# A change to a kernel

A Trainium2 kernel in raw Bass. Each change is traced through the code before it is run; then its result is given, and at the end why.

## The inputs

From the reference program:

~~~python
kernel_name = 'mk_gnn_preln_d4_gnn_r8_d1b04e'
~~~

The reference program's inputs, by name, type and shape:

~~~text
x: float32 [6250, 96]
src: int32 [206250]
dst: int32 [206250]
edge_attr_32: float32 [206250, 32]
edge_attr_96: float32 [206250, 96]
L0_gnn_W1: float32 [96, 192]
L0_gnn_b1: float32 [192]
L0_gnn_W2: float32 [192, 96]
L0_gnn_b2: float32 [96]
L0_gnn_eps: float32 [1]
L1_gnn_We: float32 [32, 96]
L1_gnn_be: float32 [96]
L1_gnn_W1: float32 [96, 96]
L1_gnn_b1: float32 [96]
L1_gnn_W2: float32 [96, 96]
L1_gnn_b2: float32 [96]
L1_gnn_gamma: float32 [96]
L1_gnn_beta: float32 [96]
L2_gnn_W_in: float32 [96, 96]
L2_gnn_b_in: float32 [96]
L2_gnn_gcn_W: float32 [3, 96, 96]
L2_gnn_gcn_b: float32 [3, 96]
L2_gnn_W_out: float32 [96, 96]
L2_gnn_b_out: float32 [96]
L3_gnn_W: float32 [3, 96, 96]
L3_gnn_att_src: float32 [3, 4, 24]
L3_gnn_att_dst: float32 [3, 4, 24]
L3_gnn_bias: float32 [3, 96]
~~~

## The kernel

This version passes the check below. Parts that the changes do not touch are left out, as marked.

~~~python
import concourse.bass as bass
from concourse import mybir
from contextlib import ExitStack
def gnn_kernel(nc, x, src, dst, edge_attr_32, edge_attr_96, L0_W1, L0_b1, L0_W2, L0_b2, L0_eps,
               L1_We, L1_be, L1_W1, L1_b1, L1_W2, L1_b2, L1_gamma, L1_beta,
               L2_W_in, L2_b_in, L2_gcn_W, L2_gcn_b, L2_W_out, L2_b_out,
               L3_W, L3_att_src, L3_att_dst, L3_bias, out):
    f32, i32, bf16, f16 = mybir.dt.float32, mybir.dt.int32, mybir.dt.bfloat16, mybir.dt.float16
    ALU, ACT, AX = mybir.AluOpType, mybir.ActivationFunctionType, mybir.AxisListType
    DVE, PE, SP, ACTE = (mybir.EngineType.DVE, mybir.EngineType.PE, mybir.EngineType.SP,
                         mybir.EngineType.Activation)
    ds = bass.ds
    P = 128
    N, D = x.shape
    E = src.shape[0]
    DE = edge_attr_32.shape[1]
    LAYERS, HEADS, C = L3_att_src.shape
    WT = D + HEADS
    NB = -(-N // P)
    Q = 4
# ... lines 21 to 24 left out
    U = 8
    BT = P // HEADS
    TILES = -(-(-(-E // P) + NB) // BT) * BT
    STEPS = -(-TILES // P) * P
    GROUPS = TILES // U
    ITERS = GROUPS // 2
    UN = 4
    ROUNDS = GROUPS // UN
    BATCHES = TILES // BT
    BG = BT // U
# ... lines 35 to 47 left out
    RING = 10
    ROWS_OF_STRIP = 2
    STRIPS = -(-NB // ROWS_OF_STRIP)
    SORTED = -(-EF // P) * P
    PAIR_STEPS = 2 * STRIPS
    assert BATCHES % 2 == 0 and GROUPS % UN == 0 and UN == BG == 4 and STEPS <= 4 * 512 and 0 < REM < P
# ... lines 54 to 56 left out
    with ctx:
        def sb(name, shape, dt=f32):
            return ctx.enter_context(nc.sbuf_tensor("sb_" + name, shape, dt))
        def sem(name):
            return ctx.enter_context(nc.semaphore(name))
# ... lines 62 to 68 left out
        X = sb("X", [P, NBP, D])
        H = sb("H", [P, NBP, D])
        ACC = sb("ACC", [P, NBP, WT])
        CUT = sb("CUT", [P, BATCHES, P + 1], bf16)
        FORE = sb("FORE", [P, BATCHES, P + HEADS], bf16)
        AFT = sb("AFT", [P, BATCHES, P], bf16)
        JOIN = sb("JOIN", [1, BATCHES])
        IDX = sb("IDX", [P, STEPS], i32)
        REL = sb("REL", [P, STEPS], bf16)
        OUT = sb("OUT", [P, STEPS], bf16)
        EB = sb("EB", [65, STEPS], i32)
        HOT = sb("HOT", [P, 8, U, P])
        G = sb("G", [P, 8, U, WT])
        EA = sb("EA", [P, 2, U * D])
# ... lines 83 to 89 stand in the diff
        iota_row = sb("iota_row", [P, P])
        iota_col = sb("iota_col", [P, 1])
        ident = sb("ident", [P, P])
        ones = sb("ones", [P, P])
        WTS = sb("WTS", [D, 14, D])
        WE = sb("WE", [P, P // DE, D])
        ROWS = sb("ROWS", [P, 7 + 4 * LAYERS, D])
        BCOL = sb("BCOL", [D, 3])
        DD = sb("DD", [P, NBP, HEADS])
        DDP = sb("DDP", [P, NBP, PARTS, HEADS], bf16)
        dinv = sb("dinv", [P, NBP])
        stat = sb("stat", [P, 2, NBP])
        epsp = sb("epsp", [P, 1])
        valid = sb("valid", [P, 1])
        plan = sb("plan", [P, 8])
        fronts_of = sb("fronts_of", [P, NBP])
        block_starts = DD[:, :, 0]
        tiles_i = sb("tiles_i", [P, 3], i32)
        row_i = sb("row_i", [P, KC], i32)
        H_flat = H[:, :, :].rearrange("p b d -> p (b d)")
        ACC_flat = ACC[:, :, :].rearrange("p b d -> p (b d)")
        G_flat = G[:, :, :, :].rearrange("p s k d -> p (s k d)")
        HOT_flat = HOT[:, :, :, :].rearrange("p s k n -> p (s k n)")
# ... lines 113 to 116 left out
        zb, zT, hid = (a.rearrange("p (q a) -> p q a", q=2) for a in (
            HOT_flat[:, 7 * U * P:8 * U * P], EA_flat[:, 0:1024], G_flat[:, 8 * U * WT - 1024:8 * U * WT]))
        assert 4 * STEPS + P // BT * P <= 8 * U * P
        ring = G_flat[:, 0:RING * ROWS_OF_STRIP * WIDE // 2].bitcast(f16)\
                     .rearrange("p (r s n) -> p r s n", r=RING, s=ROWS_OF_STRIP)
        row_parts = HOT_flat[:, 0:NB * PARTS * D // 2].bitcast(bf16).rearrange("p (s t d) -> p s t d", s=NB, t=PARTS)
# ... lines 123 to 130 left out
        keys = [G_flat[:, spare:spare + SORTED], HOT_flat[:, 3 * STEPS:3 * STEPS + SORTED]]
        src_k, place, alone, low = (a[:, 0:SORTED] for a in (H_flat, H_flat[:, 2 * STEPS:], ACC_flat, ACC_flat[:, STEPS:]))
        slot_of, tally, mark = keys[0].bitcast(i32), keys[1][:, 0:SORTED // 2].bitcast(f16), ACC_flat[:, 0:SORTED]
        assert SORTED <= STEPS and spare + SORTED <= 8 * U * WT
        win_i = [H_flat[:, n * STEPS:(n + 1) * STEPS].bitcast(i32) for n in range(2)]
        win_f = [H_flat[:, 2 * STEPS:3 * STEPS], G_flat[:, 0:STEPS]]
        ind = dabs = ACC_flat[:, 0:STEPS]
# ... lines 138 to 143 stand in the diff
        by_tile16 = HOT_flat[:, 2 * STEPS:3 * STEPS].bitcast(bf16)[:, 0:TILES].rearrange("p (b t) -> p b t", t=BT)
        lane_of = HOT_flat[:, 4 * STEPS:4 * STEPS + P // BT * P].rearrange("p (q l) -> p q l", l=P)
        iota_k = HOT_flat[:, 3 * STEPS:4 * STEPS]
        dst_i = HOT_flat[0:EP, 0:EF].bitcast(i32)
        dst_block = HOT_flat[0:EP, EF:2 * EF].bitcast(bf16)[:, 0:EF]
        upper = HOT_flat[0:NB, 2 * EF:2 * EF + P][:, 0:NB]
        step_of = HOT_flat[0:NB, 2 * EF + P:2 * EF + 2 * P][:, 0:NB]
        edge_dv = HOT_flat[0:NB, 2 * EF + 2 * P:2 * EF + 3 * P]
        cnt = HOT_flat[:, 2 * EF + 3 * P:2 * EF + 3 * P + NB + 1]
        assert 2 * EF + 4 * P <= 3 * STEPS and NB < P
        less = ACC_flat[0:EP, 0:EF].bitcast(bf16)[:, 0:EF]
        ACCF = ACC[:, :, 0:D]
        SB3 = SB[:, :].rearrange("p (t h) -> p t h", h=HEADS)
        heads = EA_flat[:, 0:2 * P].bitcast(i32)
# ... lines 158 to 163 stand in the diff
        R_GCNB, R_GATB, R_ASRC, R_ADST = 7, 7 + LAYERS, 7 + 2 * LAYERS, 7 + 3 * LAYERS
        W_L0A, W_L0B, W_L0C, W_L0D, W_L11, W_L12, W_IN, W_GCN, W_OUT = 0, 1, 2, 3, 4, 5, 6, 7, 10
        W_GAT = 11
        TURNED = [W_IN, W_GCN, W_GCN + 1, W_GCN + 2, W_OUT]
        x_in, dst_in, const_in, weights_in = sem("x_in"), sem("dst_in"), sem("const_in"), sem("weights_in")
        src_in, places_in, zeros_ready, zeroed = sem("src_in"), sem("places_in"), sem("zeros_ready"), sem("zeroed")
        slots_ready, scattered = sem("slots_ready"), [sem(f"scattered{n}") for n in range(4)]
        parts_ready = sem("parts_ready")
        iota_done, consts_done = sem("iota_done"), sem("consts_done")
        setup_operand, setup_product = sem("setup_operand"), sem("setup_product")
        plan_ready = sem("plan_ready")
        rows_in, windows_in = sem("rows_in"), sem("windows_in")
        chain = sem("chain")
        var_ready, root_ready = sem("var_ready"), sem("root_ready")
        table_ready, table_stored = sem("table_ready"), sem("table_stored")
# ... lines 179 to 190 stand in the diff
        NAMES += [f"strip_in{n}" for n in range(RING)] + [f"tile_in{n}" for n in range(UN)]
        SEM = {n: sem(n) for n in NAMES}
# ... lines 193 to 203 stand in the diff
        spread = {n: NG for n in ("sums_made", "sums_added", "sums_taken", "front_built")}
        spread |= {"virtual_made": 1, "virtual_ready": 1, "strip_read": NG * STRIPS}
        spread |= {f"strip_in{s}": 16 * (FIRST_STRIPS[s] + NG // 2 * PAIR_STEPS // RING) for s in range(RING)}
        attrs = {"attr_in0": ITERS * U * 16, "attr_in1": ITERS * U * 16, "rows_ready": GROUPS}
        dense = {n: NG for n in ("prepared", "staged", "flipped", "lifted", "made", "taken")}
        MOVES = {
            "sum_attr": segment | tiles,
            "sum_relu": gather | segment | attrs | {"ea_flipped": GROUPS, "ea_lifted": GROUPS,
                                                    "ea_product": 2 * GROUPS, "summed": 2 * GROUPS},
            "spread": spread,
            "attend": segment | {"idx_ready": BATCHES, "rows_ready": GROUPS, "lane_step": LANE_STEPS * BATCHES,
                                 "lane_ask": LANE_ASKS * BATCHES, "lane_reply": LANE_ASKS * BATCHES,
                                 "exponent": 2 * BATCHES, "exp_made": 2 * BATCHES}
                      | {n: GROUPS for n in ("hot_read", "st_ready", "d_product", "d_copied")},
# ... lines 218 to 225 left out
        PLAN = [("L0", "sum_attr"), ("L0sum", "spread"), ("L0mlp", "mlp2"), ("L1", "sum_relu"),
# ... lines 227 to 240 left out
        GATHERED = {name: [sem(f"gathered{slot}_{name}") for slot in range(UN if kind != "attend" else 8)]
                    for name, kind in PLAN if "idx_ready" in MOVES[kind]}
        class Stage:
            def __init__(self, name):
                n = [a for a, _ in PLAN].index(name)
                self.base = {s: START.get(s, 0) + sum(MOVES[k].get(s, 0) for _, k in PLAN[:n]) for s in NAMES}
                self.gathered = GATHERED.get(name)
                self.end = {s: self.base[s] + MOVES[PLAN[n][1]].get(s, 0) for s in NAMES}
        def freed(t, slots):
            return t.base["seg_done"] - slots
# ... lines 251 to 258 left out
        def strip_count(t, pair, q):
            slot = (STRIPS + q) % RING
# ... lines 261 to 264 left out
        def _(sp):
            for to, of in ((src_rows, src), (dst_rows, dst)):
                sp.dma_start(to[0:ET - 1, :], of[0:(ET - 1) * P].rearrange("(r e) -> r e", e=P)).then_inc(rows_in, 16)
            sp.dma_start(src_rows[ET - 1:ET, :], src[E - P:E].unsqueeze(0)).then_inc(rows_in, 16)
            sp.dma_start(dst_rows[ET - 1:ET, P - REM:P], dst[E - REM:E].unsqueeze(0)).then_inc(rows_in, 16)
# ... lines 270 to 300 left out
            def store_table(to, of):
                tables[0] += 1
                sp.wait_ge(table_ready, tables[0])
                sp.dma_start(to.rearrange("(b p) d -> p b d", p=P), of).then_inc(table_stored, 16)
            def store_groups(t, to, of):
                by_block = to.rearrange("(b p) d -> p b d", p=P)
                with sp.Fori(0, NG) as g:
                    sp.wait_ge(SEM["taken"], g + (t.base["taken"] + 1))
                    sp.dma_start(by_block[:, ds(Q * g, Q), :], of[:, ds(Q * g, Q), :]).then_inc(table_stored, 16)
            def load_attrs(t, attr, width, freed):
                at, name = t.base[freed], SEM[freed]
                for half in range(2):
                    e = firsts(half * U, U, SP)
                    for n in range(U):
                        sp.dma_start(EA[:, half, n * width:(n + 1) * width],
                                     attr[ds(e[n], P), :]).then_inc(SEM[f"attr_in{half}"], 16)
                with sp.Fori(1, ITERS) as it:
                    e = firsts(2 * U * it, 2 * U, SP)
                    for half in range(2):
                        sp.wait_ge(name, 2 * it + (at + half - 1))
                        for n in range(U):
                            sp.dma_start(EA[:, half, n * width:(n + 1) * width],
                                         attr[ds(e[half * U + n], P), :]).then_inc(SEM[f"attr_in{half}"], 16)
            def load_tiles(t, attr):
                with sp.Fori(0, ROUNDS) as it:
                    for half in range(2):
                        e = firsts(UN * U * it + 2 * U * half, 2 * U, SP)
                        for j in range(2 * half, 2 * half + 2):
                            sp.wait_ge(SEM["seg_done"], UN * it + (freed(t, UN) + j + 1))
# ... lines 330 to 332 left out
            def load_strips(t):
# ... lines 334 to 339 left out
                with sp.Fori(0, NG // 2) as pair:
                    for q in range(PAIR_STEPS):
                        slot, k = (STRIPS + q) % RING, q % STRIPS
                        n = min(ROWS_OF_STRIP, NB - ROWS_OF_STRIP * k)
                        sp.wait_ge(SEM["strip_read"], PAIR_STEPS * pair + (t.base["strip_read"] + STRIPS + q + 1 - RING))
                        sp.dma_start(ring[:, slot, 0:n, :], counts[ds(2 * pair + q // STRIPS, 1), :,
                                                                   ROWS_OF_STRIP * k:ROWS_OF_STRIP * k + n, :].squeeze(0))\
                          .then_inc(SEM[f"strip_in{slot}"], 16)
            sp.wait_ge(table_ready, 1)
            load_tiles(Stage("L0"), edge_attr_96)
            sp.wait_ge(SEM["seg_done"], Stage("L0").end["seg_done"])
# ... lines 351 to 367 left out
        def _(pool):
# ... lines 369 to 374 left out
            nc.gpsimd.iota(place.bitcast(i32), [[1, SORTED]], base=1, channel_multiplier=LOCAL).then_inc(places_in, 1)
# ... lines 376 to 385 left out
            def row_of(to, index, rows, landed):
                pool.indirect_dma_start(to, None, rows, bass.IndirectOffsetOnAxis(ap=index, axis=0)).then_inc(landed, 16)
            def sums_of(t):
                with pool.Fori(0, ROUNDS) as it:
                    for pair in range(UN // 2):
                        pool.wait_ge(SEM["idx_ready"], UN // 2 * it + (t.base["idx_ready"] + pair + 1))
                        pool.sem_inc(idx_seen, 1)
                        for n in range(2 * U):
                            slot = 2 * pair + n // U
                            row_of(G[:, slot, n % U, 0:D], NOW[:, pair, n:n + 1], table, t.gathered[slot])
            def attention_rows(t):
                with pool.Fori(0, BATCHES // 2) as it:
                    for half in range(2):
                        for q in range(BG):
                            pool.wait_ge(SEM["seg_done"], 8 * it + (freed(t, 8) + BG * half + q + 1))
# ... lines 401 to 408 left out
            def stage_blocks(t, z):
                def stage(g, half):
                    pool.wait_ge(SEM["prepared"], g + (t.base["prepared"] + 1))
                    pool.wait_ge(SEM["flipped"], g + (t.base["flipped"] - 1))
                    pool.tensor_copy(zb[:, half, 0:Q * D].rearrange("p (b d) -> p b d", b=Q),
                                     z[:, ds(Q * g, Q), 0:D]).then_inc(SEM["staged"], 1)
# ... lines 415 to 434 left out
        def _(act):
            act.wait_ge(zeros_ready, 1)
            for g in range(NG):
                width = WIDE if g < NG - 1 else 2 * P
                act.dma_start(counts[g, :, 0:NB, 0:width],
                              zeros[:, 0:width].unsqueeze(1).broadcast_to([P, NB, width])).then_inc(zeroed, 16)
            roots = [0]
            def root(to, of):
                roots[0] += 1
                act.wait_ge(var_ready, roots[0])
                nc.scalar.activation(to, of, ACT.Sqrt).then_inc(root_ready, 1)
# ... lines 446 to 451 left out
            def lift_mlp(t, halves, bias):
                def copy(g, half):
                    act.wait_ge(SEM["flipped"], g + (t.base["flipped"] + 1))
                    nc.scalar.activation(zT[0:D, half, :], psA[0:D, :], ACT.Copy).then_inc(SEM["lifted"], 1)
                    for q in range(halves):
                        act.wait_ge(SEM["hid_product"], halves * g + (t.base["hid_product"] + q + 1))
                        nc.scalar.activation(hid[0:D, q, :], (psB, psC)[q][0:D, :], ACT.Relu,
                                             bias=BCOL[:, bias + q:bias + q + 1]).then_inc(SEM["hid_ready"], 1)
                in_pairs(act, copy)
            for n, (q, c) in enumerate(CUTS):
                act.wait_ge(cuts_product, n + 1)
# ... lines 463 to 469 stand in the diff
            root(stat[:, 1, :], stat[:, 0, :])
            t = Stage("L1")
            def lift_attrs(half, at):
                act.wait_ge(SEM["ea_flipped"], at)
                half %= 2
                nc.scalar.activation(EA[:, half, U * DE:U * DE + 2 * P], psA[:, 0:2 * P], ACT.Copy)\
                  .then_inc(SEM["ea_lifted"], 1)
# ... lines 477 to 486 stand in the diff
            attr_round(ROUNDS - 1, range(UN - 1))
            relu(UN - 1, t.end["summed"])
            lift_mlp(Stage("L1mlp"), 1, 2)
            root(HOT[:, 0, 1, 0:D], HOT[:, 0, 1, 0:D])
# ... lines 491 to 495 left out
            for l in range(LAYERS):
                lift(Stage(f"gat{l}"))
                t = Stage(f"attend{l}")
                def logits(slot, it, n):
                    act.wait_ge(SEM["hot_read"], 8 * it + (t.base["hot_read"] + n + 1))
                    act.wait_ge(SEM["d_product"], 8 * it + (t.base["d_product"] + n))
                    nc.scalar.activation(ST[:, 0:4, :], psA[:, :].rearrange("p (a b) -> p a b", a=4), ACT.Copy)
                    nc.scalar.activation(ST[:, 4:8, :], psB[:, :].rearrange("p (a b) -> p a b", a=4), ACT.Copy)\
                      .then_inc(SEM["st_ready"], 1)
                    act.wait_ge(SEM["d_product"], 8 * it + (t.base["d_product"] + n + 1))
                    part = U * PARTS * HEADS
                    nc.scalar.activation(DL[:, slot // BG, slot % BG * part:(slot % BG + 1) * part],
# ... lines 508 to 524 stand in the diff
                batch(BATCHES // 2 - 1, 0)
                batch(BATCHES // 2 - 1, 1, more=False)
        @block.tensor
        def _(pe):
            for name, value in START.items():
                if name != "acc_step":
# ... lines 531 to 544 left out
            for c in range(4):
                part = ind[0:NB, c * quarter:(c + 1) * quarter]
                nc.tensor.matmul(sums[c // 2][:, c % 2, 0:quarter], edge_dv[:, :], part, start=True, stop=True)
                last = nc.tensor.matmul((psA, psB, psC, psD)[c][:, 0:quarter], ones[0:NB, :], part, start=True, stop=True)
# ... lines 549 to 566 left out
            for n, (q, c) in enumerate(CUTS):
                if n >= 4:
                    pe.wait_ge(cuts_copied, n - 3)
# ... lines 570 to 572 left out
            pe.wait_ge(cuts_copied, len(CUTS))
# ... lines 574 to 616 left out
            def segment_group(t, it, unroll, n, hot, slot, width):
                bank = sums[n % 2]
                pe.wait_ge(SEM["acc_step"], unroll * U * it + (t.base["acc_step"] + U * (n - 1)))
# ... lines 620 to 622 left out
                last.then_inc(SEM["seg_done"], 1)
            def tile_sums(t, width):
                with pe.Fori(0, ROUNDS) as it:
                    for j in range(UN):
                        pe.wait_ge(SEM["hot_built"], UN * it + (t.base["hot_built"] + j + 1))
# ... lines 628 to 630 left out
            def spread_stage(t):
# ... lines 632 to 645 left out
                def pair_of_sums(pair, first):
                    for q in range(PAIR_STEPS):
                        half, k, slot = 1 - q // STRIPS, q % STRIPS, (STRIPS + q) % RING
# ... lines 649 to 651 left out
                        pe.wait_ge(SEM[f"strip_in{slot}"], strip_count(t, pair, q))
# ... lines 653 to 666 left out
            tile_sums(Stage("L0"), D + 1)
            pe.wait_ge(SEM["acc_step"], Stage("L0").end["acc_step"])
# ... lines 669 to 686 left out
            def attr_round(it, slots):
                for j in slots:
                    nxt = j + 1
# ... lines 690 to 692 left out
            def relu_sum(it, j):
                pe.wait_ge(SEM["hot_built"], UN * it + (t.base["hot_built"] + j + 1))
                pe.wait_ge(SEM["rows_ready"], UN * it + (t.base["rows_ready"] + j + 1))
# ... lines 696 to 713 left out
            for l in range(LAYERS):
                dense_stage(Stage(f"gat{l}"), W_GAT + l)
                t2 = Stage(f"attend{l}")
                def flip_hot(slot, it, n):
                    pe.wait_ge(SEM["hot_built"], 8 * it + (t2.base["hot_built"] + n + 1))
                    pe.wait_ge(SEM["st_ready"], 8 * it + (t2.base["st_ready"] + n))
# ... lines 720 to 722 left out
                    last.then_inc(SEM["hot_read"], 1)
                def logits(it, n):
                    b = blocks(8 * U * it + U * n, U, PE)
                    pe.wait_ge(SEM["st_ready"], 8 * it + (t2.base["st_ready"] + n + 1))
                    pe.wait_ge(SEM["d_copied"], 8 * it + (t2.base["d_copied"] + n))
                    part = PARTS * HEADS
                    for k in range(U):
                        last = nc.tensor.matmul(psC[:, k * part:(k + 1) * part], ST[:, k, :],
                                                DDP[:, ds(b[k], 1), :, :].rearrange("p b s h -> p (b s h)"),
                                                start=True, stop=True)
                    last.then_inc(SEM["d_product"], 1)
# ... lines 734 to 752 left out
                def batch(it, half, more=True):
                    nxt, other = (it + half, 1 - half) if more else (None, None)
# ... lines 755 to 790 left out
        def _(dve):
# ... lines 792 to 807 left out
            v.memset(plan[:, 7:8], 0.0).then_inc(SEM["acc_step"], START["acc_step"])
            dve.wait_ge(SEM["acc_step"], START["acc_step"])
# ... lines 810 to 990 left out
            for n in range(2):
                link(v.tensor_tensor(by_tile, counts[n], tile_of.unsqueeze(1).broadcast_to([P, BATCHES, BT]), ALU.mult))
# ... lines 993 to 1003 left out
            link(v.tensor_scalar(same, head_f, lone[:, 0:1], None, ALU.is_equal))
            for n, (to, order) in enumerate(((FORE[:, :, 0:P], ALU.is_lt), (AFT[:, :, :], ALU.is_gt))):
                link(v.tensor_scalar(side, iota_row[:, :], iota_col[:, 0:1], None, order))
                link(v.tensor_tensor(side, side, same, ALU.mult))
                link(v.tensor_scalar(side16, side, -1.0, BIG, ALU.add, ALU.mult))
                link(v.tensor_tensor(by_tile, counts[1 - n], own[n][:, 0:BATCHES].unsqueeze(2).broadcast_to([P, BATCHES, BT]),
                                     ALU.is_equal))
                link(v.tensor_scalar(by_tile16, by_tile, -1.0, BIG, ALU.add, ALU.mult))
                link(v.tensor_tensor(to.rearrange("p b (t h) -> p b t h", h=HEADS),
                                     by_tile16.unsqueeze(3).broadcast_to([P, BATCHES, BT, HEADS]),
                                     side16.rearrange("p (t h) -> p t h", h=HEADS).unsqueeze(1)
                                     .broadcast_to([P, BATCHES, BT, HEADS]), ALU.min))
            prior = HOT_flat[:, STEPS:STEPS + BATCHES * HEADS].rearrange("p (b h) -> p b h", h=HEADS)
            link(v.memset(prior, 0.0))
            link(v.tensor_tensor(prior[:, 1:BATCHES, :],
                                 ends[:, BT - 1:TILES - 1:BT].unsqueeze(2).broadcast_to([P, BATCHES - 1, HEADS]),
                                 own[0][:, 1:BATCHES].unsqueeze(2).broadcast_to([P, BATCHES - 1, HEADS]), ALU.is_equal))
            link(v.tensor_tensor(prior, prior, same[:, 0:HEADS].unsqueeze(1).broadcast_to([P, BATCHES, HEADS]), ALU.mult))
            link(v.tensor_scalar(FORE[:, :, P:P + HEADS], prior, -1.0, BIG, ALU.add, ALU.mult))
            dve.wait_ge(x_in, 32)
# ... lines 1024 to 1034 stand in the diff
                for k in range(U):
                    to = ACC[:, ds(b[k], 1), 0:width].squeeze(1)
                    v.tensor_tensor(to, to, sums[n % 2][:, k // 4, k % 4 * width:(k % 4 + 1) * width], ALU.add)\
                     .then_inc(SEM["acc_step"], 1)
# ... lines 1039 to 1046 stand in the diff
                    v.tensor_copy(NOW[:, pair, 0:2 * U], IDX[:, ds(UN * U * it + 2 * U * pair, 2 * U)])\
                     .then_inc(SEM["idx_ready"], 1)
                def turn(it, slots):
                    for j in slots:
                        if j < UN - 1:
# ... lines 1052 to 1054 left out
                        add_up(t, it, UN, j, width)
                        if gathers and j % 2 and len(slots) == UN:
                            sources(it + 1, j // 2)
                for pair in range(UN // 2 if gathers else 0):
                    sources(0, pair)
                ready(0, 0)
                with dve.Fori(0, ROUNDS - 1) as it:
                    turn(it, range(UN))
                turn(ROUNDS - 1, range(UN - 1))
                add_up(t, ROUNDS - 1, UN, UN - 1, width)
            def take(t, use, banks=(psD, psC), prepare=None):
# ... lines 1066 to 1087 left out
            def take_sums(t):
# ... lines 1089 to 1093 left out
                def use(n, half, g, blocks_of=Q):
# ... lines 1095 to 1100 left out
                    to = ACC[:, ds(Q * g, blocks_of), 0:D]
                    v.tensor_tensor(to, to, parted[:, 0:blocks_of, :], ALU.add).then_inc(SEM["sums_taken"], 1)
# ... lines 1103 to 1112 left out
                with dve.Fori(0, NG // 2 - 1) as pair:
# ... lines 1114 to 1119 left out
            t0 = Stage("L0")
# ... lines 1121 to 1134 left out
            take_sums(Stage("L0sum"))
            take(Stage("L0mlp"), lambda g, p: v.tensor_tensor(X[:, ds(Q * g, Q), :], p, X[:, ds(Q * g, Q), :], ALU.add),
                 banks=(psD, psD))
            normalise()
            link(v.tensor_tensor(ACCF, H[:, :, :], over_blocks(row(R_BE)), ALU.add))
# ... lines 1140 to 1145 stand in the diff
                for q in range(2):
                    dve.wait_ge(SEM["ea_product"], 2 * UN * it + (t1.base["ea_product"] + 2 * j + q + 1))
                    v.tensor_tensor(G[:, j, 4 * q:4 * q + 4, 0:D], G[:, j, 4 * q:4 * q + 4, 0:D],
                                    (psB, psC)[q][:, 0:4 * D].rearrange("p (k d) -> p k d", k=4), ALU.add)\
                     .then_inc(SEM["summed"], 1)
            sum_stage(t1, D, add_product)
            take(Stage("L1mlp"), lambda g, p: v.tensor_tensor(
                H[:, ds(Q * g, Q), :], p, row(R_L1B2).broadcast_to([P, Q, D]), ALU.add), banks=(psD, psD))
            hot0, hot1 = HOT[:, 0, 0, 0:D], HOT[:, 0, 1, 0:D]
# ... lines 1155 to 1159 left out
            link(v.tensor_tensor(H[:, :, :], H[:, :, :], over_blocks(HOT[:, 0, 0:1, 0:D]), ALU.subtract))
# ... lines 1161 to 1164 left out
            hot2 = HOT[:, 0, 2, 0:D]
# ... lines 1166 to 1169 left out
            link(v.tensor_tensor(H[:, :, :], H[:, :, :], over_blocks(HOT[:, 0, 0:1, 0:D]), ALU.mult))
# ... lines 1171 to 1173 left out
            take(Stage("in"), lambda g, p: v.tensor_tensor(
                H[:, ds(Q * g, Q), :], p, row(R_BIN).broadcast_to([P, Q, D]), ALU.add))
# ... lines 1176 to 1188 left out
            for l in range(LAYERS):
# ... lines 1190 to 1193 left out
                def split(g, p):
# ... lines 1195 to 1197 left out
                    part_step(v.tensor_tensor(ACC[:, ds(Q * g, Q), 0:D], p,
                                              dinv[:, ds(Q * g, Q)].unsqueeze(2).broadcast_to([P, Q, D]), ALU.mult), g, 1)
# ... lines 1200 to 1207 left out
            take(t, lambda g, p: v.tensor_tensor(X[:, ds(Q * g, Q), :], p, X[:, ds(Q * g, Q), :], ALU.add),
                 prepare=prepare_hop(LAYERS, t))
            normalise()
            for l in range(LAYERS):
                score = Stage(f"gat{l}")
                def attend_to(g, p):
                    part = ds(Q * g, Q)
                    by_head = [H[:, part, :], HOT_flat[:, 0:Q * D].rearrange("p (b d) -> p b d", b=Q)]
                    dve.wait_ge(SEM["taken"], g + score.base["taken"])
                    v.tensor_copy(ACC[:, part, 0:D], p)
                    for n, r in enumerate((R_ASRC, R_ADST)):
                        last = v.tensor_tensor(by_head[n], p, row(r + l).broadcast_to([P, Q, D]), ALU.mult)
                    last.then_inc(SEM["scored"], 1)
                    dve.wait_ge(SEM["scored"], g + (score.base["scored"] + 1))
                    for n, to in enumerate((ACC[:, part, D:WT], DD[:, part, :])):
                        last = v.tensor_reduce(to, by_head[n].rearrange("p b (h c) -> p b h c", h=HEADS), AX.X, ALU.add)
                    return last
                take(score, attend_to)
                for s in range(PARTS):
                    link(v.tensor_copy(DDP[:, :, s, :], DD[:, :, :]))
# ... lines 1228 to 1240 stand in the diff
                run, scan, diag = LW[:, 0, 0:P], LW[:, 1, 0:P], LW[:, 2, :]
                top, worth = LW[:, 1, 0:P], lone[0:1, 4:8]
                class Lanes:
                    def __init__(self, it, half, steps, asks):
                        self.it, self.half, self.steps, self.asks = it, half, steps, asks
# ... lines 1246 to 1257 left out
                def head(it, half, adds):
# ... lines 1259 to 1261 left out
                    for q in range(BG):
                        dve.wait_ge(t.gathered[BG * half + q], 16 * U * it + 16 * U)
                    ask_lane(v.tensor_tensor(SB3, G[:, BG * half:BG * (half + 1), :, D:WT].rearrange("p s k h -> p (s k) h"),
                                             OUT[:, ds(BT * batch_no, BT)].unsqueeze(2).broadcast_to([P, BT, HEADS]),
                                             ALU.add))
                    step(v.tensor_copy(cut_now[:, :], CUT[:, ds(batch_no, 1), :].squeeze(1)))
                    step(v.tensor_scalar(diag[:, P:P + HEADS], ident[:, P - HEADS:P], lone[:, 1:2], None, ALU.mult))
                    adds(2)
# ... lines 1270 to 1304 left out
                def tail(it, half):
# ... lines 1306 to 1309 left out
                    dve.wait_ge(SEM["d_copied"], 8 * it + (t.base["d_copied"] + BG * half + BG))
# ... lines 1311 to 1333 left out
                    dve.wait_ge(SEM["acc_step"], 8 * U * it + (t.base["acc_step"] + BT * half))
                    steps_done()
                    node = ACC[:, ds(b[0], 1), :].squeeze(1)
                    sums_of_node = node[:, 0:D].rearrange("p (h c) -> p h c", h=HEADS)
                    step(v.tensor_tensor(sums_of_node, sums_of_node,
                                         scales[:, :].unsqueeze(2).broadcast_to([P, HEADS, C]), ALU.mult))
                    step(v.tensor_tensor(node[:, D:WT], node[:, D:WT], scales[:, :], ALU.mult))
                    assert (lanes.steps, lanes.asks) == (LANE_STEPS, LANE_ASKS)
                def weigh(slot):
                    rows = G[:, slot, :, 0:D].rearrange("p k (h c) -> p k h c", h=HEADS)
                    w = WB[:, slot % BG * U:(slot % BG + 1) * U, :]
                    v.tensor_tensor(rows, rows, w.unsqueeze(3).broadcast_to([P, U, HEADS, C]), ALU.mult)\
                     .then_inc(SEM["rows_ready"], 1)
                class Adds:
                    def __init__(self, it, half):
                        self.it, self.half, self.tile, self.blocks = it, half, 0, None
                    def __call__(self, n):
                        for k in range(self.tile, self.tile + n):
                            group = BG * self.half + k // U
                            if k % U == 0:
                                self.blocks = blocks(8 * U * self.it + U * group, U, DVE)
                                dve.wait_ge(SEM["seg_done"], 8 * self.it + (t.base["seg_done"] + group + 1))
# ... lines 1356 to 1358 left out
                            else:
                                dve.wait_ge(SEM["acc_step"], 8 * U * self.it + (t.base["acc_step"] + BT * self.half + k))
                            to = ACC[:, ds(self.blocks[k % U], 1), :].squeeze(1)
                            v.tensor_tensor(to, to, sums[group % 2][:, k % U // 4, k % 4 * WT:(k % 4 + 1) * WT], ALU.add)\
                             .then_inc(SEM["acc_step"], 1)
                        self.tile += n
                def batch(it, half, more=True, last=False):
                    tail(it, half)
# ... lines 1367 to 1392 stand in the diff
                    batch(it, 1)
                batch(BATCHES // 2 - 1, 0, last=True)
                batch(BATCHES // 2 - 1, 1, more=False, last=True)
                dve.wait_ge(SEM["acc_step"], t.end["acc_step"])
                link(v.tensor_scalar(ACC[:, :, D:WT], ACC[:, :, D:WT], 1e-16, None, ALU.add))
                link(v.reciprocal(ACC[:, :, D:WT], ACC[:, :, D:WT]))
                for h in range(HEADS):
                    part = ACC[:, :, h * C:(h + 1) * C]
                    link(v.tensor_tensor(part, part, ACC[:, :, D + h:D + h + 1].broadcast_to([P, NBP, C]), ALU.mult))
# ... lines 1402 to 1425 left out
~~~

## The check

Each version is built for the chip and then run in the instruction-level simulator with its race detector on. The run must end, and the outputs must be finite and agree with the reference within bounds. A version can fail by a data race, a semaphore race, a deadlock, NaN or inf, wrong values, a read of memory that it has not written, or a refusal by the build. The simulator fills memory that was never written with NaN and refuses most reads of bytes that still belong to an earlier tile.

## Change 1, to the kernel above

~~~diff
--- before.py
+++ after.py
@@ -83,7 +83,6 @@
         NOW = sb("NOW", [P, 2, BT], i32)
         SB = sb("SB", [P, P])
         LW = sb("LW", [P, 4, P + HEADS])
-        WB = sb("WB", [P, BT, HEADS])
         scales = sb("scales", [P, HEADS])
         cut_now = sb("cut_now", [P, P + 1], bf16)
         lone = sb("lone", [P, 8])
@@ -138,6 +137,8 @@
         first = ACC_flat[:, STEPS:2 * STEPS]
         keep = ACC_flat[:, 2 * STEPS:3 * STEPS]
         block_of = G_flat[:, STEPS:2 * STEPS]
+        apart = [HOT[:, 2, :, :], H_flat[:, 0:U * P].rearrange("p (k n) -> p k n", k=U)]
+        REL_neg = [HOT_flat[:, 3 * U * P:3 * U * P + TILES], H_flat[:, U * P:U * P + TILES]]
         begins, ends, chained = (H_flat[:, n * STEPS:(n + 1) * STEPS] for n in range(3))
         starts = HOT_flat[:, 0:STEPS]
         by_tile = HOT_flat[:, STEPS:STEPS + TILES].rearrange("p (b t) -> p b t", t=BT)
@@ -158,6 +159,7 @@
         edge_of = EA_flat[:, 2 * P:3 * P]
         sums = [ctx.enter_context(nc.psum_tensor(f"sums{j}", [P, 2, 512], f32)) for j in range(2)]
         psA, psB, psC, psD = (ctx.enter_context(nc.psum_tensor(f"ps{c}", [P, 512], f32)) for c in "ABCD")
+        WB = psC[:, 2 * P:3 * P].rearrange("p (t h) -> p t h", h=HEADS)
         def row(n):
             return ROWS[:, n:n + 1, :]
         R_L0B2, R_BE, R_L1B2, R_GAMMA, R_BETA, R_BIN, R_BOUT = range(7)
@@ -179,12 +181,13 @@
         feature_sums, feature_totals = sem("feature_sums"), sem("feature_totals")
         heads_in = sem("heads_in")
         idx_seen = sem("idx_seen")
+        rel_ready = sem("rel_ready")
         cuts_product, cuts_copied = sem("cuts_product"), sem("cuts_copied")
         CUTS = [(q, c) for q in range(P // BT) for c in range(0, KC, 4)]
         result_ready, out_done = sem("result_ready"), sem("out_done")
         NAMES = ["idx_ready", "attr_in0", "attr_in1", "hot_built", "rows_ready",
                  "seg_done", "acc_step", "ea_flipped", "ea_lifted", "ea_product", "summed",
-                 "hot_read", "st_ready", "d_product", "d_copied",
+                 "apart_made", "hot_read", "st_ready", "d_product", "d_copied",
                  "lane_step", "lane_ask", "lane_reply", "exponent", "exp_made",
                  "strip_read", "sums_made", "sums_added", "sums_taken", "front_built", "virtual_made", "virtual_ready",
                  "prepared", "staged", "flipped", "lifted", "hid_product", "hid_ready", "made", "taken", "scored", "hop_step", "part_step"]
@@ -193,11 +196,11 @@
         START = {"seg_done": 8, "acc_step": 2 * U, "flipped": 2, "made": 2, "strip_read": RING} | {n: 2 for n in (
             "sums_made", "sums_taken")} | {n: 1 for n in (
             "lifted", "taken", "hid_ready", "ea_lifted", "summed", "st_ready", "d_product",
-            "d_copied")}
+            "d_copied", "hot_built")}
         LANE_STEPS, LANE_ASKS = 22, 5
         HEAD_STEPS, HEAD_ASKS = 11, 4
         gather = {"idx_ready": GROUPS // 2}
-        segment = {"hot_built": GROUPS, "seg_done": GROUPS, "acc_step": TILES}
+        segment = {"apart_made": GROUPS, "hot_built": GROUPS, "seg_done": GROUPS, "acc_step": TILES}
         PARTED = PARTS + 1
         tiles = {f"tile_in{n}": ROUNDS * U * 16 for n in range(UN)}
         FIRST_STRIPS = [len(range(s, STRIPS, RING)) for s in range(RING)]
@@ -463,7 +466,21 @@
                 to = CUT[:, 4 * c + q:min(4 * (c + 4), BATCHES):4, 0:P]
                 nc.scalar.activation(to, (psA, psB, psC, psD)[n % 4][:, 0:to.shape[1] * P].rearrange("p (b e) -> p b e", e=P),
                                      ACT.Copy, scale=-BIG).then_inc(cuts_copied, 1)
+            def hot_of(t, to, k, n, slots, place=0):
+                act.wait_ge(SEM["seg_done"], n + (freed(t, slots) + 1))
+                act.wait_ge(SEM["hot_built"], n + t.base["hot_built"])
+                for c in range(U):
+                    last = nc.scalar.activation(apart[place][:, c, :], iota_row[:, :], ACT.Abs,
+                                                bias=REL_neg[place][:, ds(k + c, 1)])
+                last.then_inc(SEM["apart_made"], 1)
+                act.wait_ge(SEM["apart_made"], n + (t.base["apart_made"] + 1))
+                nc.scalar.activation(HOT[:, to, :, :], apart[place], ACT.Relu, bias=1.0, scale=-1.0)\
+                  .then_inc(SEM["hot_built"], 1)
             root(stat[:, 1, :], stat[:, 0, :])
+            act.wait_ge(rel_ready, 1)
+            with act.Fori(0, ROUNDS) as it:
+                for j in range(UN):
+                    hot_of(Stage("L0"), j % 2, UN * U * it + U * j, UN * it + j, 2)
             root(dinv[:, :], dinv[:, :])
             act.wait_ge(const_in, 14 * 16)
             lift_mlp(Stage("L0mlp"), 2, 0)
@@ -477,10 +494,13 @@
             def relu(half, at):
                 act.wait_ge(SEM["summed"], at)
                 nc.scalar.activation(G[:, half, :, 0:D], G[:, half, :, 0:D], ACT.Relu).then_inc(SEM["rows_ready"], 1)
+            act.wait_ge(rel_ready, 2)
             lift_attrs(0, t.base["ea_flipped"] + 1)
+            hot_of(t, 0, 0, 0, 2)
             def attr_round(it, slots):
                 for j in slots:
                     lift_attrs(j + 1, UN * it + (t.base["ea_flipped"] + j + 2))
+                    hot_of(t, (j + 1) % 2, UN * U * it + U * (j + 1), UN * it + (j + 1), 2)
                     relu(j, 2 * UN * it + (t.base["summed"] + 2 * j + 2))
             with act.Fori(0, ROUNDS - 1) as it:
                 attr_round(it, range(UN))
@@ -508,17 +528,30 @@
                                          psC[:, 0:part], ACT.Copy).then_inc(SEM["d_copied"], 1)
                 def exps(half, it):
                     act.wait_ge(SEM["exponent"], 4 * it + (t.base["exponent"] + 2 * half + 1))
-                    nc.scalar.activation(WB[:, :, :], SB3, ACT.Exp)
+                    nc.scalar.activation(WB, SB3, ACT.Exp)
                     nc.scalar.activation(G[:, BG * half:BG * (half + 1), :, D:WT].rearrange("p s k h -> p (s k) h"),
                                          SB3, ACT.Exp).then_inc(SEM["exp_made"], 1)
                     act.wait_ge(SEM["exponent"], 4 * it + (t.base["exponent"] + 2 * half + 2))
                     nc.scalar.activation(lone[0:1, 4:8], lone[0:1, 4:8], ACT.Exp).then_inc(SEM["exp_made"], 1)
+                def hot(slot, it, n):
+                    hot_of(t, slot, 8 * U * it + U * n, 8 * it + n, 8, place=1)
+                act.wait_ge(rel_ready, 3 + l)
                 for q in range(BG):
+                    hot(q, 0, q)
                     logits(q, 0, q)
                 def batch(it, half, more=True):
+                    nxt, n = BG * (1 - half), BG * (half + 1)
+                    if more:
+                        hot(nxt, it, n)
+                        hot(nxt + 1, it, n + 1)
                     exps(half, it)
-                    for q in range(BG if more else 0):
-                        logits(BG * (1 - half) + q, it, BG * (half + 1) + q)
+                    if more:
+                        logits(nxt, it, n)
+                        hot(nxt + 2, it, n + 2)
+                        logits(nxt + 1, it, n + 1)
+                        hot(nxt + 3, it, n + 3)
+                        logits(nxt + 2, it, n + 2)
+                        logits(nxt + 3, it, n + 3)
                 with act.Fori(0, BATCHES // 2 - 1) as it:
                     batch(it, 0)
                     batch(it, 1)
@@ -1024,11 +1057,9 @@
             dve.wait_ge(const_in, 14 * 16)
             normalise()
             v.memset(G[:, 0:UN, :, D:D + 1], 1.0).then_inc(table_ready, 1)
+            dve.wait_ge(cuts_copied, len(CUTS))
+            v.tensor_scalar(REL_neg[0], REL[:, 0:TILES], -1.0, None, ALU.mult).then_inc(rel_ready, 1)
             link(v.memset(ACC[:, :, :], 0.0))
-            def build_hot(half, k):
-                v.tensor_tensor(HOT[:, half, :, :], iota_row[:, :].unsqueeze(1).broadcast_to([P, U, P]),
-                                REL[:, ds(k, U)].unsqueeze(2).broadcast_to([P, U, P]), ALU.is_equal)\
-                 .then_inc(SEM["hot_built"], 1)
             def add_up(t, it, unroll, n, width):
                 b = blocks(unroll * U * it + U * n, U, DVE)
                 dve.wait_ge(SEM["seg_done"], unroll * it + (t.base["seg_done"] + n + 1))
@@ -1039,8 +1070,6 @@
                     dve.wait_ge(SEM["acc_step"], unroll * U * it + (t.base["acc_step"] + U * n + k + 1))
             def sum_stage(t, width, prepare, gathers=True):
                 def ready(it, j):
-                    dve.wait_ge(SEM["seg_done"], UN * it + (freed(t, 2) + j + 1))
-                    build_hot(j % 2, UN * U * it + U * j)
                     if prepare:
                         prepare(it, j)
                 def sources(it, pair):
@@ -1140,6 +1169,7 @@
             v.memset(plan[:, 7:8], 0.0).then_inc(table_ready, 1)
             dve.wait_ge(table_stored, STORED[0])
             link(v.tensor_copy(ACCF, H[:, :, :]))
+            v.tensor_scalar(REL_neg[0], REL[:, 0:TILES], -1.0, None, ALU.mult).then_inc(rel_ready, 1)
             t1 = Stage("L1")
             def add_product(it, j):
                 dve.wait_ge(t1.gathered[j], 16 * U * it + 16 * U)
@@ -1228,13 +1258,13 @@
                     if s < PARTS - 1:
                         link(v.tensor_tensor(DD[:, :, :], DD[:, :, :], DDP[:, :, s, :], ALU.subtract))
                 dve.wait_ge(table_stored, STORED[1 + l])
+                v.tensor_scalar(REL_neg[1], REL[:, 0:TILES], -1.0, None, ALU.mult).then_inc(rel_ready, 1)
                 def sources(it, half):
                     v.tensor_copy(NOW[:, half, :], IDX[:, ds(2 * BT * it + BT * half, BT)])\
                      .then_inc(SEM["idx_ready"], 1)
                 for half in range(2):
                     sources(0, half)
                 link(v.memset(ACC[:, :, :], 0.0))
-                dve.wait_ge(cuts_copied, len(CUTS))
                 link(v.memset(lone[:, :], -BIG))
                 t = Stage(f"attend{l}")
                 leaky = lambda to, of: v.scalar_tensor_tensor(to, of, SLOPE, of, ALU.mult, ALU.max)
@@ -1367,26 +1397,15 @@
                     if not last:
                         sources(it + 1, half)
                     adds = Adds(it, half)
-                    def hot_next(q):
-                        if more:
-                            build_hot(BG * (1 - half) + q, 8 * U * it + U * (BG * (half + 1) + q))
                     weigh(BG * half)
                     weigh(BG * half + 1)
-                    hot_next(0)
                     weigh(BG * half + 2)
-                    hot_next(1)
                     adds(1)
                     weigh(BG * half + 3)
-                    adds(1)
-                    hot_next(2)
-                    adds(1)
-                    hot_next(3)
-                    adds(5)
+                    adds(7)
                     if more:
                         head(it + half, 1 - half, adds)
                     adds(BT - adds.tile)
-                for q in range(BG):
-                    build_hot(q, U * q)
                 head(0, 0, lambda n: None)
                 with dve.Fori(0, BATCHES // 2 - 1) as it:
                     batch(it, 0)
~~~

### Trace

1. The hunks, in order.
 - `WB` in SBUF is removed.
 - `apart` and `REL_neg` are added as views: HOT slot 2 and `HOT_flat[3072:3072+TILES]` for place 0, `H_flat[0:1024]` and `H_flat[1024:1024+TILES]` for place 1.
 - `WB` becomes `psC[:, 256:384]`.
 - Semaphores `rel_ready` and `apart_made` are added. `hot_built` gets a start credit of 1, and `segment` counts `apart_made`.
 - On ACT, `hot_of` is added with an L0 loop, calls in the L1 rounds and calls in the attention batches. `exps` writes the new `WB`.
 - On DVE, three kinds of `REL_neg` writes are added, `cuts_copied` is waited for earlier, and `build_hot` goes with its `seg_done` wait, its prologue and `hot_next`.

2. The arithmetic. `REL` was compared with `iota_row`. Now `Abs(iota - rel)` is followed by `Relu(1 - a)`. For an integer rel of 5, iota 5 gives 1, iota 4 gives 0, and iota 90 gives Relu(-84) = 0. A pad value outside 0..127 gives 0 everywhere. The bias is `[P,1]` fp32 in SBUF, which the Trainium skill allows for ACTIVATE as a per-partition pointer. Values are right.

3. `hot_built` counts. L0 base is 1. Group 0 waits `hot_built >= 1`, met by the start credit. PE then waits `base + 1 = 2`, met by the Relu. Group n waits n + 1, so the previous Relu has finished reading `apart` before the Abs writes restart. `apart_made >= n + base + 1` orders the Relu after the eight Abs instructions; the increment is on the last of them, and ScalarE is strict FIFO. In L0, n runs from 0 to GROUPS-1. In L1 there is one hot in front, 4(ROUNDS-1) in the loop and 3 at the end, which is GROUPS. In attention there are 4 in front, then 4 per batch with `more`, which is also GROUPS. The bases agree.

4. HOT reuse. In L0, n=0 waits `seg_done >= 8-2+1 = 7`, met by START 8. n=2 waits 9, which is group 0 done, and it reuses slot 0. In attention, group 8 (slot 0) waits `base+1`, which is group 0 done. The removed DVE wait only guarded HOT; `add_up` keeps its own `seg_done` wait, and `add_product` keeps `gathered` and `ea_product`.

5. Does `REL_neg` overlap something live? The CUTS products read set-up data in HOT. The new `dve.wait_ge(cuts_copied, len(CUTS))` stands before the first write. The L0 spread may overwrite the region through `row_parts`, and it is rewritten before L1 with `rel_ready` 2. With STEPS bounded by 4*STEPS+512 <= 8192, TILES is at most 1920, so the region ends by 4992, below `zb` at 7168. Whether a scatter still reads `tally` cannot be seen, as those lines are left out. In attention, H is scratch of `attend_to`; its reads finish before the linked DDP copies. The next layer writes H only after `acc_step` reaches `t.end`, by which time every HOT has been consumed. No conflict is shown.

6. Can ACT now stall everyone? The L0 loop follows `root(stat)`, which serves the first `normalise()`, and DVE signals `rel_ready` after that. The later `root(dinv)` uses degrees, which L0 itself accumulates. For L1, round j does lift j+1, hot j+1, relu j. Hot j+1 needs groups up to j-1 done, and relu j-1 has already been issued. No cycle.

7. Attention order. ACT in `batch(it,1)` issues `hot(0,it,8)` before `exps(1)`. It waits for group 8it segmented. Its rows need `weigh(0)`, which needs `exp_made` of the previous half, already issued. Then `hot` 10 waits for group 8it+2, and the DVE adds of the previous half precede the tail that feeds `exps(1)`. In the prologue ACT runs hot 0, logits 0, hot 1. This would stall if PE flipped 1 before the product of 0. The PE prologue is left out, and nothing printed shows that order.

8. `WB` in psC: columns. From UN == BG == 4 and U = 8, BT is 32 and HEADS is 4, so WB takes 32*4 = 128 fp32, columns 256 to 383. The d products use `part = U*PARTS*HEADS` = 32*PARTS columns from 0, so a small PARTS leaves the bytes disjoint. ACT writes fp32 to PSUM, and `weigh` has a single PSUM input, `w`. Both are legal.

9. `WB` in psC: who else is in that bank while it is read? psC has 512 fp32 columns, exactly one bank. Take it=0, half=0.
 - ACT: `exps(0,0)` writes WB and increments `exp_made`. Then `logits(4,0,4)` waits `hot_read` and `d_product`, copies psA and psB to ST, and increments `st_ready`.
 - PE: `logits(0,4)` waits `st_ready >= base+5` and `d_copied >= base+4`. The latter, with its start credit, is the copy of group 3. It then issues eight matmuls into `psC[:, k*part:...]`.
 - DVE: once the exponentials are made it runs `weigh(0)` to `weigh(3)`, each reading `WB` in psC for 8*D elements per partition.
 
 Does anything hold PE until the weighs end? `st_ready` and `d_copied` come from ACT alone. ACT's `logits` waits for PE counters only, and `hot` 6 waits `seg_done >= base-1`, met by the credit. `rows_ready`, which the weighs raise, is not waited for in the printed `logits` of PE or ACT. The old SBUF `WB` needed no such order.

10. Could unseen order close it? PE lines of `batch` are left out; a segment group waiting `rows_ready` placed before `logits` would cover some weighs. It would have to be the last group before the first product to cover all four. ACT gives a second pair: after the product, ACT reads `psC[:, 0:part]` into DL with a wait only on `d_product`, while DVE may still be in its later weighs.

11. Do disjoint columns help? The Trainium skill's PSUM page states that two different engines on one bank × quadrant collide whichever columns they touch, reads against reads included, and that the rule is to guard by bank. All operands span 128 partitions, so every quadrant is shared. In time, four weighs of 8*D elements last longer than one small Exp and two ST copies followed by matmuls, so the overlap is likely and recurs in each batch with `more`.

12. Other uses of WB. The write of the next `exps` follows `exponent`, which DVE raises in its tail after its weighs, and PE's earlier product has been copied by then. Those pairs are ordered. The open ones are PE write against DVE read, and ACT read against DVE read.

13. Weighing. The counts, the hot values and the H and HOT reuse close. The first fault met is the psC bank: PE's d products of the next half against DVE's reads of `WB`, with no printed wait between them. The forecast is a PSUM bank conflict, a data race; the doubt lies in the left-out PE batch order.

Verdict before the run: it fails with a data race (chance of passing: 36 in 100).

### Result

The version failed with a data race.

~~~text
PsumBankConflict: PSUM bank conflict (core 0): PE WRITE(psC) and the earlier DVE READ(psC) both use PSUM bank 6, partitions 0-31, and nothing orders them: the earlier instruction is DVE instruction #5069 and engine PE is only synchronized with DVE instructions through #5066.
Prior Instruction I-26319 : DVE TensorTensor out=[dt.float32@sb_G_set+2400:[[6400, 128], [100, 8], [1, 96]]] in=[dt.float32@sb_G_set+2400:[[6400, 128], [100, 8], [1, 96]], dt.float32@psC_set+352:[[512, 128], [1, 32], [0, 24]]] op=AluOpType.mult  update:S[rows_ready]++1
Current Instruction I-17616 :  PE Matmult out=[dt.float32@psC_set:[[512, 128], [1, 12]]] in=[dt.bfloat16@sb_DDP_set:R[PE_tmp_17614][[624, 128], [1, 12]], dt.bfloat16@sb_EA_set:[[3072, 128], [1, 128]]] start_tensor_calc=True stop_tensor_calc=True tile_size=(128, 128) tile_position=(0, 0) 
~~~

## Trying a fix

Step 9 found this fault. Column 352 of psC is 256 + 3·32, so DVE #5069 is `weigh` of a half's fourth slot; PE, synchronized only through #5066, writes columns 0 to 11. One cure gives `WB` storage outside PSUM: its former SBUF tensor also closes the ACT pair of step 10.

~~~diff
--- before.py
+++ after.py
@@ -84,4 +84,5 @@
         SB = sb("SB", [P, P])
         LW = sb("LW", [P, 4, P + HEADS])
+        WB = sb("WB", [P, BT, HEADS])
         scales = sb("scales", [P, HEADS])
         cut_now = sb("cut_now", [P, P + 1], bf16)
@@ -160,5 +161,4 @@
         sums = [ctx.enter_context(nc.psum_tensor(f"sums{j}", [P, 2, 512], f32)) for j in range(2)]
         psA, psB, psC, psD = (ctx.enter_context(nc.psum_tensor(f"ps{c}", [P, 512], f32)) for c in "ABCD")
-        WB = psC[:, 2 * P:3 * P].rearrange("p (t h) -> p t h", h=HEADS)
         def row(n):
             return ROWS[:, n:n + 1, :]
@@ -529,5 +529,5 @@
                 def exps(half, it):
                     act.wait_ge(SEM["exponent"], 4 * it + (t.base["exponent"] + 2 * half + 1))
-                    nc.scalar.activation(WB, SB3, ACT.Exp)
+                    nc.scalar.activation(WB[:, :, :], SB3, ACT.Exp)
                     nc.scalar.activation(G[:, BG * half:BG * (half + 1), :, D:WT].rearrange("p s k h -> p (s k) h"),
                                          SB3, ACT.Exp).then_inc(SEM["exp_made"], 1)
~~~

With `WB` in SBUF, `weigh` no longer touches psC, so neither PE's products nor ACT's copies meet it there. The tensor fitted before, and the change adds only views. No semaphore count moves, and the `exponent` and `exp_made` order around `WB` is the old one. The remaining doubt is a fault hidden behind this one: the order of ACT's `hot` calls against the left-out PE `batch`, or the reuse of `H_flat` in later layers. Chance of passing: 86 in 100.

The patched version passed the check.

The run confirms that with `WB` in SBUF the bank conflict is gone, and that neither doubt in the forecast, ACT's `hot` order or the reuse of `H_flat`, hid a second fault; the patched version was not run on a chip. The patch cures the fault and adds no wait. It gives up one part of the change, the PSUM place of `WB`, at 512 bytes of SBUF per partition.

## Why change 1 failed

The deciding rule is in the message and in the Trainium skill's PSUM page: two engines may not use one bank × quadrant unordered, whatever the columns. A chip would be harmed: overlap there raises `PSUM_COLLISION`, status 1004, and colliding reads mostly return wrong data. The matmul and `weigh` also stood in the first passing kernel, where the SBUF `WB` protected them.

The trace in hindsight. The trace's forecast was right. Steps 9 and 11 decided it: no printed wait holds the d products behind the weighs, and disjoint columns do not help. Recounted: part is 96 columns for PARTS = 3, and `d_copied` at base+4 is the copy of group 3.

The result settles the first pair of step 10: PE's unseen order covers DVE only up to a point short of the fourth weigh. Its second pair, ACT reading psC beside DVE, was not reported; the patched version lacks it. Step 6 on what `root(dinv)` needs, step 5 on what CUTS reads and step 12 on where `exponent` is raised rest on left-out lines; step 11's durations are an estimate.

To carry over. When a buffer moves from SBUF into spare columns of a PSUM tensor, list every access of any engine to that bank and find the order, direct or through other engines, for each cross-engine pair that shares a 32-partition quadrant, reads against reads included. Where the same change moves a wait or an increment to another engine, trace again whether the order it gave still holds.
